# A change to a kernel

A Trainium2 kernel in Tile for eight cores. Each change is traced through the code before it is run; then its result is given, and at the end why.

## The reference

~~~python
import numpy as np
import jax
import jax.numpy as jnp
def _softmax(x, axis=-1):
    return jax.nn.softmax(x, axis=axis)
def _gelu(x):
    return jax.nn.gelu(x, approximate=True)
def _silu(x):
    return jax.nn.silu(x)
def _sigmoid(x):
    return jax.nn.sigmoid(x)
def _layernorm(x, axis=-1, eps=1e-05):
    m = jnp.mean(x, axis=axis, keepdims=True)
    v = jnp.var(x, axis=axis, keepdims=True)
    return (x - m) / jnp.sqrt(v + eps)
def _scatter_add(tgt, idx, src, axis=0):
    return tgt.at[idx].add(src)
def _segment_sum(src, seg, n):
    return jax.ops.segment_sum(src, seg, n)
kernel_name = 'mk_cond_seq_d1_seqx_r2_b22e02'
def setup_float32(seed: int=0):
    np.random.seed(seed)
    _w = jnp.asarray
    def _rec_inputs():
        import jax
        import jax.numpy as jnp
        _rk = jax.random.key(0)
        x = 1.648e-05 + 1 * jax.random.normal(jax.random.fold_in(_rk, 1), (2, 2048, 576), jnp.float32)
        _lenS = 2048 - jax.random.randint(jax.random.fold_in(_rk, 7), (2,), 0, max(1, 2048 // 4) + 1, jnp.int32)
        _lenS2 = 2048 - jax.random.randint(jax.random.fold_in(_rk, 8), (2,), 0, max(1, 2048 // 4) + 1, jnp.int32)
        cond_1152 = 0.00914911 + 1.00357 * jax.random.normal(jax.random.fold_in(_rk, 11), (2, 576), jnp.float32)
        return (x, cond_1152)
    x, cond_1152 = _rec_inputs()
    def _L0_cond_setup():
        import jax, jax.numpy as jnp
        import numpy as np
        B, L, C = (8, 512, 576)
        H = 16
        D = C // H
        FF = int(C * 4.0)
        EPS = 1e-06
        def _layernorm(x):
            mu = jnp.mean(x, axis=-1, keepdims=True)
            var = jnp.mean(jnp.square(x - mu), axis=-1, keepdims=True)
            return (x - mu) * jax.lax.rsqrt(var + EPS)
        def _modulate(x, shift, scale):
            return x * (1.0 + scale) + shift
        def _attention(h, W_qkv, b_qkv, W_proj, b_proj):
            b, l, c = h.shape
            qkv = h @ W_qkv + b_qkv
            qkv = qkv.reshape(b, l, 3, H, D)
            q, k, v = (qkv[:, :, 0], qkv[:, :, 1], qkv[:, :, 2])
            scale = D ** (-0.5)
            scores = jnp.einsum('blhd,bmhd->bhlm', q * scale, k)
            attn = jax.nn.softmax(scores, axis=-1)
            o = jnp.einsum('bhlm,bmhd->blhd', attn, v).reshape(b, l, c)
            return o @ W_proj + b_proj
        key = jax.random.key(0)
        ks = jax.random.split(key, 12)
        s = 0.02
        return {'x': jax.random.normal(ks[0], (B, L, C), jnp.float32), 'c': jax.random.normal(ks[1], (B, 1, C), jnp.float32), 'W_qkv': jax.random.normal(ks[2], (C, 3 * C), jnp.float32) * s, 'b_qkv': jnp.zeros((3 * C,), jnp.float32), 'W_proj': jax.random.normal(ks[3], (C, C), jnp.float32) * s, 'b_proj': jnp.zeros((C,), jnp.float32), 'W_fc1': jax.random.normal(ks[4], (C, FF), jnp.float32) * s, 'b_fc1': jnp.zeros((FF,), jnp.float32), 'W_fc2': jax.random.normal(ks[5], (FF, C), jnp.float32) * s, 'b_fc2': jnp.zeros((C,), jnp.float32), 'W_ada': jax.random.normal(ks[6], (C, 6 * C), jnp.float32) * s, 'b_ada': jnp.zeros((6 * C,), jnp.float32)}
    _L0_cond_all = _L0_cond_setup()
    _L0_cond_in = {k: v for k, v in _L0_cond_all.items() if k in ('W_qkv', 'b_qkv', 'W_proj', 'b_proj', 'W_fc1', 'b_fc1', 'W_fc2', 'b_fc2', 'W_ada', 'b_ada')}
    del _L0_cond_all
    return {'x': x, 'cond_1152': cond_1152, 'L0_cond_W_qkv': _L0_cond_in['W_qkv'], 'L0_cond_b_qkv': _L0_cond_in['b_qkv'], 'L0_cond_W_proj': _L0_cond_in['W_proj'], 'L0_cond_b_proj': _L0_cond_in['b_proj'], 'L0_cond_W_fc1': _L0_cond_in['W_fc1'], 'L0_cond_b_fc1': _L0_cond_in['b_fc1'], 'L0_cond_W_fc2': _L0_cond_in['W_fc2'], 'L0_cond_b_fc2': _L0_cond_in['b_fc2'], 'L0_cond_W_ada': _L0_cond_in['W_ada'], 'L0_cond_b_ada': _L0_cond_in['b_ada']}
def reference_float32(x, cond_1152, L0_cond_W_qkv, L0_cond_b_qkv, L0_cond_W_proj, L0_cond_b_proj, L0_cond_W_fc1, L0_cond_b_fc1, L0_cond_W_fc2, L0_cond_b_fc2, L0_cond_W_ada, L0_cond_b_ada):
    import jax
    import jax.numpy as jnp
    def _L0_cond_ref(x, c, W_qkv, b_qkv, W_proj, b_proj, W_fc1, b_fc1, W_fc2, b_fc2, W_ada, b_ada):
        import jax, jax.numpy as jnp
        import numpy as np
        B, L, C = (8, 512, 576)
        H = 16
        D = C // H
        FF = int(C * 4.0)
        EPS = 1e-06
        def _layernorm(x):
            mu = jnp.mean(x, axis=-1, keepdims=True)
            var = jnp.mean(jnp.square(x - mu), axis=-1, keepdims=True)
            return (x - mu) * jax.lax.rsqrt(var + EPS)
        def _modulate(x, shift, scale):
            return x * (1.0 + scale) + shift
        def _attention(h, W_qkv, b_qkv, W_proj, b_proj):
            b, l, c = h.shape
            qkv = h @ W_qkv + b_qkv
            qkv = qkv.reshape(b, l, 3, H, D)
            q, k, v = (qkv[:, :, 0], qkv[:, :, 1], qkv[:, :, 2])
            scale = D ** (-0.5)
            scores = jnp.einsum('blhd,bmhd->bhlm', q * scale, k)
            attn = jax.nn.softmax(scores, axis=-1)
            o = jnp.einsum('bhlm,bmhd->blhd', attn, v).reshape(b, l, c)
            return o @ W_proj + b_proj
        ada = jax.nn.silu(c) @ W_ada + b_ada
        shift_msa, scale_msa, gate_msa, shift_mlp, scale_mlp, gate_mlp = jnp.split(ada, 6, axis=-1)
        h = _modulate(_layernorm(x), shift_msa, scale_msa)
        x = x + gate_msa * _attention(h, W_qkv, b_qkv, W_proj, b_proj)
        h = _modulate(_layernorm(x), shift_mlp, scale_mlp)
        mlp = jax.nn.gelu(h @ W_fc1 + b_fc1, approximate=True) @ W_fc2 + b_fc2
        x = x + gate_mlp * mlp
        return x
    x = _L0_cond_ref(x, cond_1152[:, None, :], L0_cond_W_qkv, L0_cond_b_qkv, L0_cond_W_proj, L0_cond_b_proj, L0_cond_W_fc1, L0_cond_b_fc1, L0_cond_W_fc2, L0_cond_b_fc2, L0_cond_W_ada, L0_cond_b_ada)
    return x
_drawn_inputs = setup_float32
def setup_float32(seed=0):
    import zlib
    import numpy as np
    out = dict(_drawn_inputs(seed))
    spreads = {'L0_cond_b_qkv': (0.0, 0.61),
     'L0_cond_b_proj': (0.0, 0.1),
     'L0_cond_b_fc1': (0.0, 0.426),
     'L0_cond_b_fc2': (0.0, 0.271),
     'L0_cond_b_ada': (0.0, 0.1)}
    factors = {}
    for name, (base, spread) in spreads.items():
        noise = np.random.default_rng([zlib.crc32(name.encode()), seed]).standard_normal(out[name].shape)
        drawn = base * np.exp(spread * noise) if base else spread * noise
        out[name] = jnp.asarray(drawn.astype(out[name].dtype))
    for name, factor in factors.items():
        out[name] = (out[name] * factor).astype(out[name].dtype)
    return out
def setup_inputs():
    return {k: jnp.asarray(v).astype(jnp.bfloat16) for k, v in setup_float32(0).items()}
def reference(**inputs):
    out = reference_float32(**{k: v.astype(jnp.float32) for k, v in inputs.items()})
    return jax.tree.map(lambda v: v.astype(jnp.bfloat16), out)
~~~

## The kernel

This version passes the check below.

~~~python
import concourse.bass as bass
import concourse.tile as tile
from concourse import mybir
from concourse.masks import make_identity
from contextlib import ExitStack
BF = mybir.dt.bfloat16
F32 = mybir.dt.float32
ACT = mybir.ActivationFunctionType
ALU = mybir.AluOpType
B, L, C, H, D, FF = 2, 2048, 576, 16, 36, 2304
GROUPS = [list(range(8))]
KT = [(k * 128, min(128, C - k * 128)) for k in range(5)]
NS = 0.513
R = 64
EPS = 1e-6
def input_shard_spec():
    return {
        "x": (("core_a",), None, None),
        "cond_1152": (("core_a",), None),
    }
def kernel(tc, ins, outs):
    with ExitStack() as es:
        es.enter_context(tc.manual_schedule(engines={mybir.EngineType.PE, mybir.EngineType.Pool}))
        _body(tc, es, ins, outs)
class Misc:
    SWITCH = 218.0
    def __init__(self):
        self.tasks = []
        self.done = set()
        self.now = 0.0
        self.open = None
    def add(self, gen, tag=None, chain=None, cost=0.0, front=False):
        t = {"g": gen, "tag": tag, "chain": chain, "ready": 0.0, "cost": cost}
        if front:
            self.tasks.insert(front - 1, t)
        else:
            self.tasks.append(t)
    def left(self):
        return sum(max(0.0, t["cost"]) for t in self.tasks)
    def _pick(self, force):
        if self.open is not None:
            return self.open
        seen = set()
        best = None
        for t in self.tasks:
            if t["chain"] not in seen or t["chain"] is None:
                if t["ready"] <= self.now:
                    return t
                if best is None or t["ready"] < best["ready"]:
                    best = t
            seen.add(t["chain"])
        if force and best is not None:
            self.now = max(self.now, best["ready"])
            return best
        return None
    def step(self, force=False):
        t = self._pick(force)
        if t is None:
            return None
        try:
            v = next(t["g"])
        except StopIteration:
            self.tasks.remove(t)
            if t["tag"]:
                self.done.add(t["tag"])
            self.open = None
            return 0.0
        if isinstance(v, tuple):
            t["ready"] = self.now + v[1]
            self.open = None
            return 0.0
        self.open = t
        t["cost"] -= v
        self.now += v
        return v
    def run(self, budget):
        spent = 0.0
        while spent < budget:
            v = self.step()
            if v is None:
                break
            spent += v
        if spent:
            self.now += self.SWITCH
        return spent
    def need(self, tag):
        while tag not in self.done:
            assert self.step(force=True) is not None
    def drain(self):
        while self.tasks:
            self.step(force=True)
def _body(tc, es, ins, outs):
    nc = tc.nc
    ec = es.enter_context
    x, cond, out = ins["x"], ins["cond_1152"], outs[0]
    w_qkv, b_qkv = ins["L0_cond_W_qkv"], ins["L0_cond_b_qkv"]
    w_proj, b_proj = ins["L0_cond_W_proj"], ins["L0_cond_b_proj"]
    w_fc1, b_fc1 = ins["L0_cond_W_fc1"], ins["L0_cond_b_fc1"]
    w_fc2, b_fc2 = ins["L0_cond_W_fc2"], ins["L0_cond_b_fc2"]
    w_ada, b_ada = ins["L0_cond_W_ada"], ins["L0_cond_b_ada"]
    cp = ec(tc.sbuf_pool(name="const", bufs=1))
    wk = ec(tc.sbuf_pool(name="work", bufs=2))
    ovA = ec(tc.sbuf_pool(name="ovA", bufs=1))
    ovB = ec(tc.sbuf_pool(name="ovB", bufs=1))
    ovX = ec(tc.sbuf_pool(name="ovX", bufs=1))
    psS = ec(tc.psum_pool(name="psS", bufs=2))
    psA = ec(tc.psum_pool(name="psA", bufs=1))
    psM = ec(tc.psum_pool(name="psM", bufs=2))
    def kn_aug(k):
        return 128 if k < 4 else 65
    def load_ktiled(dst, w, b, c0, c1, eng):
        eng.dma_start(out=dst[:, 0:4, :], in_=w[0:512, c0:c1].rearrange("(k p) c -> p k c", p=128))
        eng.dma_start(out=dst[0:64, 4, :], in_=w[512:576, c0:c1])
        eng.dma_start(out=dst[64:65, 4, :], in_=b[c0:c1].rearrange("(o c) -> o c", o=1))
    ET = mybir.EngineType
    start = ExitStack()
    start.enter_context(tc.manual_schedule(engines={ET.PE, ET.Pool, ET.DVE, ET.Activation, ET.SP}))
    ident = cp.tile([128, 128], BF, name="ident")
    make_identity(nc, ident[:])
    crow = cp.tile([1, C], BF, name="crow")
    nc.sync.dma_start(out=crow[:], in_=cond[:, :])
    wadaA = ovA.tile([128, 5, 2, C], BF, name="wadaA", offset=0)
    wadaB = ovB.tile([128, 5, 4, C], BF, name="wadaB", offset=0)
    def ada_w(kn, k, sec, c0, c1):
        return wadaA[0:kn, k, sec, c0:c1] if sec < 2 else wadaB[0:kn, k, sec - 2, c0:c1]
    xT = [cp.tile([128, 5, 512], BF, name=f"xT{rc}") for rc in range(4)]
    xr = [ovX.tile([128, 4, C], BF, name=f"xr{rc}", offset=4608 * rc) for rc in range(4)]
    def load_xr(rc, eng):
        eng.dma_start(out=xr[rc][:], in_=x[0, rc * 512:(rc + 1) * 512, :].rearrange("(t p) c -> p t c", p=128))
    def load_xT(rc, eng):
        rows = slice(rc * 512, (rc + 1) * 512)
        eng.dma_start_transpose(xT[rc][:, 0:4, :], x[0, rows, 0:512])
        eng.dma_start_transpose(xT[rc][:, 4:5, :], x[0, rows, 448:576])
    nc.sync.dma_start(out=xr[0][:, 0:2, :], in_=x[0, 0:256, :].rearrange("(t p) c -> p t c", p=128))
    wA = wadaA[:].rearrange("p k s c -> p k (s c)")
    nc.scalar.dma_start(out=wA[64:65, 4, :], in_=b_ada[0:1152].rearrange("(o c) -> o c", o=1))
    nc.scalar.dma_start(out=wA[0:64, 4, :], in_=w_ada[512:576, 0:1152])
    nc.scalar.dma_start(out=wA[:, 0:4, :], in_=w_ada[0:512, 0:1152].rearrange("(k p) c -> p k c", p=128))
    pid_s = nc.sync.partition_id()
    hg_s = nc.sync.snap(pid_s % 4)
    wraw = ovA.tile([128, 5, 3, 144], BF, name="wraw", offset=11520)
    braw = cp.tile([1, 3, 144], BF, name="braw")
    for s in range(3):
        c0 = hg_s * 144 + s * C
        nc.sync.dma_start(out=wraw[:, 0:4, s, :], in_=w_qkv[0:512, bass.ds(c0, 144)].rearrange("(k p) c -> p k c", p=128))
    nc.sync.dma_start(out=wraw[64:128, 4, :, :], in_=w_qkv[512:576, :].rearrange("p (s c) -> p s c", s=3)[:, :, bass.ds(hg_s * 144, 144)])
    nc.sync.dma_start(out=braw[:], in_=b_qkv[:].rearrange("(o s c) -> o s c", o=1, s=3)[:, :, bass.ds(hg_s * 144, 144)])
    pid_p = nc.gpsimd.partition_id()
    hg_p = nc.gpsimd.snap(pid_p % 4)
    zero = cp.tile([128, 512], BF, name="zero")
    nc.gpsimd.memset(zero[:], 0.0)
    onec = cp.tile([128, 1], BF, name="onec")
    nc.vector.memset(onec[:], 1.0)
    ones = cp.tile([1, 128], BF, name="ones")
    nc.vector.memset(ones[:], 1.0)
    nhalf = cp.tile([128, 4], F32, name="nhalf")
    nc.vector.memset(nhalf[:], -0.5)
    wq = cp.tile([128, 5, 432], BF, name="wq")
    nc.vector.memset(wq[0:64, 4, :], 0.0)
    lcs = cp.tile([128, 4], BF, name="lcs")
    nc.vector.memset(lcs[:], -1.0)
    nc.vector.memset(lcs[:, 3:4], 0.0)
    lsh = cp.tile([128, 5, 4], BF, name="lsh")
    nc.vector.memset(lsh[:], 0.0)
    e3 = cp.tile([1, 4], BF, name="e3")
    nc.vector.memset(e3[:], 0.0)
    nc.vector.memset(e3[:, 3:4], 1.0)
    stg = [cp.tile([128, 8, 64], BF, name=f"stg{i}") for i in range(4)]
    for t in stg:
        nc.vector.memset(t[:, :, 36:64], 0.0)
        nc.vector.memset(t[:, 4:8, 36:37], 1.0)
    def pm():
        return psM.tile([128, 512], F32, name="pm", tag="pm")
    pc = pm()
    for k, (k0, kn) in enumerate(KT):
        nc.tensor.matmul(pc[0:kn, k:k + 1], crow[0:1, k0:k0 + kn], ones[0:1, 0:1], start=(k == 0), stop=True, skip_group_check=True)
    ccol = cp.tile([128, 5], F32, name="ccol")
    nc.vector.memset(ccol[:], 0.0)
    nc.vector.tensor_copy(ccol[:, 0:4], pc[:, 0:4])
    nc.vector.tensor_copy(ccol[0:64, 4:5], pc[0:64, 4:5])
    sg = cp.tile([128, 5], F32, name="sg")
    nc.scalar.activation(sg[:], ccol[:], ACT.Tanh, scale=0.5)
    for h in range(2):
        if h:
            nc.sync.dma_start(out=xr[0][:, 2:4, :], in_=x[0, 256:512, :].rearrange("(t p) c -> p t c", p=128))
        hs = slice(256 * h, 256 * h + 256)
        nc.sync.dma_start_transpose(xT[0][:, 0:4, hs], x[0, hs, 0:512])
        nc.sync.dma_start_transpose(xT[0][:, 4:5, hs], x[0, hs, 448:576])
    for rc in range(1, 4):
        load_xr(rc, nc.sync)
        load_xT(rc, nc.sync)
    nc.vector.tensor_scalar(sg[:], sg[:], 0.5, 0.5, ALU.mult, ALU.add)
    scol = cp.tile([128, 5], BF, name="scol")
    nc.vector.tensor_mul(scol[:], sg[:], ccol[:])
    nc.vector.memset(scol[64:65, 4:5], 1.0)
    nm2 = cp.tile([4, 1], F32, name="nm2")
    nc.vector.tensor_scalar(nm2[:], ident[0:4, 2:3], -1.0, None, ALU.mult)
    sbc = cp.tile([128, 5, 128], BF, name="sbc")
    v = cp.tile([128, 16, 4, 64], BF, name="v")
    nc.vector.memset(v[:, :, :, 36:64], 0.0)
    nc.vector.memset(v[:, :, :, 36:37], 1.0)
    def ada_cols(sec, p4):
        pa = pm()
        for j, (j0, jn) in enumerate(KT):
            o0 = p4 if j == 4 else 0
            for k in range(5):
                nc.tensor.matmul(pa[o0:o0 + jn, j:j + 1], ada_w(kn_aug(k), k, sec, j0, j0 + jn), scol[0:kn_aug(k), k:k + 1],
                                 start=(j == 0 and k == 0), stop=(k == 4), skip_group_check=True)
        return pa
    aug = {}
    rsr = cp.tile([128, 16], F32, name="rsr")
    stt = {}
    def warm(n):
        pw = psS.tile([128, 2, 512], F32, name="s")
        for _ in range(n):
            nc.tensor.matmul(pw[:, 0, :], ident[:], zero[:], start=True, stop=True)
    def stats(rc, i0, i1):
        if rc not in stt:
            stt[rc] = wk.tile([128, 4, 12], F32, name="st1")
        for i in range(i0, i1):
            nc.vector.bn_stats(stt[rc][:, i, 0:6], xr[rc][:, i, 0:288])
            nc.vector.bn_stats(stt[rc][:, i, 6:12], xr[rc][:, i, 288:576])
    def stats_end(rc, i0, i1):
        n = i1 - i0
        mv = wk.tile([128, 4, 2], F32, name="mv1")
        for i in range(i0, i1):
            nc.vector.bn_aggr(mv[:, i, :], stt[rc][:, i, :])
        ve = wk.tile([128, 4], F32, name="ve1")
        nc.vector.tensor_scalar_add(ve[:, i0:i1], mv[:, i0:i1, 1], EPS)
        rs = rsr[:, 4 * rc + i0:4 * rc + i1]
        nc.gpsimd.tensor_tensor(rs, ve[:, i0:i1], nhalf[:, 0:n], ALU.pow)
        a = wk.tile([128, 4, 4], BF, name="aug")
        m = mv[:, i0:i1, 0:1]
        nc.vector.tensor_copy(a[:, i0:i1, 0:1], m)
        nc.vector.tensor_copy(a[:, i0:i1, 2:3], m)
        nc.vector.tensor_sub(a[:, i0:i1, 1:2], m, a[:, i0:i1, 0:1])
        nc.vector.tensor_mul(a[:, i0:i1, 3:4], ve[:, i0:i1].rearrange("p (a b) -> p a b", b=1), rs.rearrange("p (a b) -> p a b", b=1))
        aug[rc] = a
    def aug_rows(rc, i0, i1, e):
        pt = psM.tile([4, 4, 128], BF, name="pm", tag="pm")
        for i in range(i0, i1):
            nc.tensor.transpose(pt[:, i, :], aug[rc][:, i, :], ident[:])
        d = xT[rc][0:4, 4, 128 * i0:128 * i1], pt[:, i0:i1, :].rearrange("p a b -> p (a b)")
        if e == "a":
            nc.scalar.copy(*d)
        else:
            nc.vector.tensor_copy(*d)
    stats(0, 0, 2)
    stats_end(0, 0, 2)
    sc1 = cp.tile([128, 5], F32, name="sc1")
    warm(12)
    pa = ada_cols(1, 64)
    nc.vector.tensor_scalar_add(sc1[:, 0:4], pa[:, 0:4], 1.0)
    nc.vector.tensor_scalar_add(sc1[64:128, 4:5], pa[64:128, 4:5], 1.0)
    pa = ada_cols(0, 64)
    KR = [slice(0, 128)] * 4 + [slice(64, 128)]
    for k in (1, 3):
        nc.scalar.activation(wq[KR[k], k, :], wraw[KR[k], k, :, :].rearrange("p s c -> p (s c)"), ACT.Copy, scale=sc1[KR[k], k:k + 1])
    for k in (0, 2, 4):
        nc.vector.tensor_scalar(wq[KR[k], k, :], wraw[KR[k], k, :, :].rearrange("p s c -> p (s c)"), sc1[KR[k], k:k + 1], None, ALU.mult)
        if k == 0:
            nc.vector.tensor_copy(lsh[:, 0:4, 3], pa[:, 0:4])
            nc.vector.tensor_copy(lsh[64:128, 4, 3:4], pa[64:128, 4:5])
    warm(4)
    aug_rows(0, 0, 2, "a")
    pb = pm()
    nc.tensor.matmul(pb[0:4, 0:432], e3[:], braw[:].rearrange("p s c -> p (s c)"), start=True, stop=False)
    for k in range(5):
        nc.tensor.matmul(pb[0:4, 0:432], lsh[KR[k], k, :], wraw[KR[k], k, :, :].rearrange("p s c -> p (s c)"), start=False, stop=False)
    for i, k in enumerate((0, 1, 2, 3, 4)):
        nc.tensor.matmul(pb[0:4, 0:432], lcs[KR[k], :], wq[KR[k], k, :], start=False, stop=(i == 4))
    hi = cp.tile([4, 432], BF, name="hi")
    nc.vector.tensor_copy(hi[:], pb[0:4, 0:432])
    nc.vector.scalar_tensor_tensor(wq[0:4, 4, :], hi[:], nm2[:, 0:1], pb[0:4, 0:432], ALU.mult, ALU.add)
    load_ktiled(wadaB[:].rearrange("p k s c -> p k (s c)"), w_ada, b_ada, 1152, 3456, nc.sync)
    xown = cp.tile([R, 8, C], BF, name="xown")
    wproj = cp.tile([128, 5, C], BF, name="wproj")
    load_ktiled(wproj, w_proj, b_proj, 0, C, nc.sync)
    w1 = cp.tile([128, 5, FF], BF, name="w1")
    load_ktiled(w1, w_fc1, b_fc1, 0, FF, nc.sync)
    w2 = cp.tile([128, 18, C], BF, name="w2")
    nc.sync.dma_start(out=w2[:], in_=w_fc2[:, :].rearrange("(k p) c -> p k c", p=128))
    b2 = cp.tile([1, C], BF, name="b2")
    nc.sync.dma_start(out=b2[:], in_=b_fc2[:].rearrange("(o c) -> o c", o=1))
    pid_v = nc.vector.partition_id()
    b4_v = nc.vector.snap((pid_v // 4) * 4)
    ot = [cp.tile([R, 640], BF, name=f"ot{i}") for i in range(2)]
    h2s = [cp.tile([128, 5, R], BF, name=f"h2{i}") for i in range(2)]
    flag = cp.tile([1, 1], mybir.dt.int32, name="flag")
    fl = cp.tile([128, 16], BF, name="fl")
    fla = cp.tile([128, 8, 16], BF, name="fla")
    qk = cp.tile([128, 4, L], BF, name="qk")
    def proj_mm(t, dst, c0, c1, k0, k1):
        rc, i = t // 4, t % 4
        for k in range(k0, k1):
            nc.tensor.matmul(dst, xT[rc][:, k, i * 128:(i + 1) * 128], wq[:, k, c0:c1], start=(k == 0), stop=(k == 4), skip_group_check=True)
    def heads(ap):
        return ap.rearrange("p (h d) -> p h d", d=36)
    def put_qk(t, ps, h0, h1):
        nc.vector.tensor_scalar(stg[t % 4][:, h0:h1, 0:36], heads(ps), rsr[:, t:t + 1], None, ALU.mult)
    def put_v(t, ps, e):
        if e == "a":
            nc.scalar.activation(v[:, t, :, 0:36], heads(ps), ACT.Copy, scale=rsr[:, t:t + 1])
        else:
            nc.vector.tensor_scalar(v[:, t, :, 0:36], heads(ps), rsr[:, t:t + 1], None, ALU.mult)
    def cols(ts, m0, m1):
        n = len(ts)
        ps = psM.tile([128, m1 - m0, n, 128], BF, name="pm", tag="pm")
        for i, t in enumerate(ts):
            for m in range(m0, m1):
                nc.tensor.transpose(ps[:, m - m0, i, :], stg[t % 4][:, 2 * m:2 * m + 2, :].rearrange("p a d -> p (a d)"), ident[:])
        nc.vector.tensor_copy(qk[:, m0:m1, ts[0] * 128:(ts[0] + n) * 128], ps[:].rearrange("p m i c -> p m (i c)"))
    def att_s(s, kt):
        st = psS.tile([128, 2, 2, 256], F32, name="s")
        for p in range(2):
            for a in range(2):
                for t in range(2):
                    k0 = kt * 128 + 64 * t
                    nc.tensor.matmul(st[64 * t:64 * t + 64, a, p, :], qk[64 * a:64 * a + 64, 2 + p, k0:k0 + 64], qk[64 * a:64 * a + 64, p, s * 256:(s + 1) * 256],
                                     start=(p == 0), stop=True, skip_group_check=True)
        pr = wk.tile([128, 2, 2, 256], BF, name="pr", bufs=5)
        nc.scalar.activation(pr[:], st[:], ACT.Exp, scale=1.0 / 6.0)
        return pr
    def att_v(pr, kt, acc):
        for p in range(2):
            for a in range(2):
                for t in range(2):
                    nc.tensor.matmul(acc[t][64 * a:64 * a + 64, p, :], v[64 * t:64 * t + 64, kt, 2 * p + a, :], pr[64 * t:64 * t + 64, a, p, :],
                                     start=(kt == 0 and p == 0), stop=(kt == 15), skip_group_check=True)
    def att_sum(acc):
        o = wk.tile([128, 2, 256], F32, name="o", bufs=1)
        nc.vector.tensor_copy(o[:], acc[0][:])
        ob = wk.tile([128, 2, 256], BF, name="ob")
        nc.vector.tensor_add(ob[:], o[:], acc[1][:])
        return ob
    send = [ovX.tile([R, 8, 144], BF, name=f"send{i}", offset=2304 * i) for i in range(2)]
    recv = [ovX.tile([R, 8, 144], BF, name=f"recv{i}", offset=4608 + 2304 * i) for i in range(2)]
    rall = cp.tile([R, 8, 16], F32, name="rall")
    def att_end(s, ob):
        sd = send[s % 2]
        pt = psM.tile([R, 4, 2, 128], BF, name="pm", tag="pm")
        for p in range(2):
            for j in range(4):
                nc.tensor.transpose(pt[:, j, p, :], ob[:, p, j * R:(j + 1) * R], ident[:])
        pv = pt[:].rearrange("q j p (a d) -> q (j p a) d", d=64)
        r = rall[:, s, :].rearrange("q (h o) -> q h o", o=1)
        nc.vector.reciprocal(r, pv[:, :, 36:37])
        nc.vector.tensor_tensor(sd[:, 0:4, :].rearrange("q j (h d) -> q (j h) d", d=36), pv[:, :, 0:36], r.to_broadcast([R, 16, 36]), ALU.mult)
        nc.vector.tensor_copy(sd[:, 4:8, :], sd[:, 0:4, :])
    def exchange(s):
        sd, rv = send[s % 2], recv[s % 2]
        with tc.collective(replica_groups=GROUPS, shared_outs=[rv[:]], sems=1) as cc:
            (sem,) = cc.sems
            inc = cc.remote_dma_broadcast_einops(rv[:], sd[:], remote_sem=sem, rearrange="R p S c -> S p R c")
            cc.wait_inc(sem, inc, acquire=[rv[:]])
    g1 = cp.tile([128, C], BF, name="g1")
    g2 = cp.tile([128, C], BF, name="g2")
    sh2 = cp.tile([128, 5], F32, name="sh2")
    sc2 = cp.tile([128, 5], F32, name="sc2")
    def gate(sec, g, hf, mul):
        cs = slice(hf * 288, (hf + 1) * 288)
        pg = pm()
        for k in range(5):
            kn = kn_aug(k)
            nc.tensor.matmul(pg[:, 0:288], sbc[0:kn, k, :], ada_w(kn, k, sec, cs.start, cs.stop), start=(k == 0), stop=(k == 4))
        nc.vector.tensor_scalar(g[:, cs], pg[:, 0:288], mul, None, ALU.mult)
    def late_weights():
        nc.vector.tensor_copy(sbc[:], scol[:].rearrange("p (k o) -> p k o", o=1).to_broadcast([128, 5, 128]))
        for hf in range(2):
            gate(2, g1, hf, 1.0)
            yield 5 * 288 * NS
        for k in range(5):
            kn = kn_aug(k)
            nc.vector.tensor_mul(wproj[0:kn, k, :], wproj[0:kn, k, :], g1[0:kn, :])
        for sec, dst, one in ((4, sc2, 1.0), (3, sh2, 0.0)):
            pa = ada_cols(sec, 0)
            nc.vector.tensor_scalar_add(dst[:, 0:4], pa[:, 0:4], one)
            nc.vector.tensor_scalar_add(dst[0:64, 4:5], pa[0:64, 4:5], one)
            yield 1300
        for hf in range(2):
            gate(5, g2, hf, 0.5)
            yield 5 * 288 * NS
        nc.vector.scalar_tensor_tensor(b2[:], b2[:], 2.0, g2[0:1, :], ALU.mult, ALU.mult)
        for k in range(18):
            nc.vector.tensor_mul(w2[:, k, :], w2[:, k, :], g2[:])
        yield 0.0
    MLP_COST = 8300.0
    def mlp(c, tail):
        q0 = 256 * c
        yield ("gap", 6500.0)
        o_ = ot[c % 2]
        nc.vector.tensor_copy(o_[:, 0:576].rearrange("p (r c) -> p r c", c=144), recv[c % 2][:, bass.ds(b4_v, 4), :])
        pt = psM.tile([128, 5, R], BF, name="pm", tag="pm")
        for k in range(5):
            nc.tensor.transpose(pt[:, k, :], o_[:, k * 128:(k + 1) * 128], ident[0:R, 0:R])
        oT = wk.tile([128, 5, R], BF, name="oT")
        nc.vector.tensor_copy(oT[:], pt[:])
        x1 = ovA.tile([128, C], F32, name=f"x1{c % 2}", offset=9216 + 2304 * (c % 2))
        st = wk.tile([R, 12], F32, name="st2")
        yield 200.0
        yield ("gap", 900.0)
        for hf in range(2):
            cs = slice(hf * 288, (hf + 1) * 288)
            pp = pm()
            for k in range(5):
                kn = kn_aug(k)
                nc.tensor.matmul(pp[0:R, 0:288], oT[0:kn, k, :], wproj[0:kn, k, cs], start=(k == 0), stop=(k == 4))
            nc.vector.tensor_add(x1[0:R, cs], pp[0:R, 0:288], xown[:, c, cs])
            nc.vector.bn_stats(st[:, 6 * hf:6 * hf + 6], x1[0:R, cs])
            yield 5 * 288 * NS
            yield ("gap", 0.0)
        mv = wk.tile([R, 2], F32, name="mv2")
        nc.vector.bn_aggr(mv[:], st[:])
        ve = wk.tile([R, 1], F32, name="ve2")
        nc.vector.tensor_scalar_add(ve[:], mv[:, 1:2], EPS)
        rs = wk.tile([R, 1], F32, name="rs2")
        nc.gpsimd.tensor_tensor(rs[:], ve[:], nhalf[0:R, 0:1], ALU.pow)
        xm = wk.tile([R, C], BF, name="xm")
        nc.vector.tensor_scalar(xm[:], x1[0:R, :], mv[:, 0:1], rs[:, 0:1], ALU.subtract, ALU.mult)
        nc.vector.tensor_copy(x1[64:128, 0:288], x1[0:64, 288:576])
        yield ("gap", 2600.0)
        pt = psM.tile([128, 5, R], BF, name="pm", tag="pm")
        h2 = h2s[c % 2]
        for k, (k0, kn) in enumerate(KT):
            nc.tensor.transpose(pt[0:kn, k, :], xm[:, k0:k0 + kn], ident[0:R, 0:R])
        for k, (k0, kn) in enumerate(KT):
            if tail and k % 2:
                nc.scalar.activation(h2[0:kn, k, :], pt[0:kn, k, :], ACT.Identity, bias=sh2[0:kn, k:k + 1], scale=sc2[0:kn, k:k + 1])
            else:
                nc.vector.tensor_scalar(h2[0:kn, k, :], pt[0:kn, k, :], sc2[0:kn, k:k + 1], sh2[0:kn, k:k + 1], ALU.mult, ALU.add)
        g = ovA.tile([128, 18, R], BF, name=f"g{c % 2}", offset=4608 * (c % 2))
        yield 200.0
        yield ("gap", 1100.0)
        for f0, n in ((0, 6), (6, 6), (12, 6)):
            w = n * R
            pf = pm()
            for i in range(n):
                for k in range(5):
                    kn = kn_aug(k)
                    nc.tensor.matmul(pf[:, i * R:(i + 1) * R], w1[0:kn, k, (f0 + i) * 128:(f0 + i + 1) * 128], h2[0:kn, k, :],
                                     start=(k == 0 and i == 0), stop=(k == 4), skip_group_check=True)
                if i % 2 and i < n - 1:
                    yield 350.0
            gd = g[:, f0:f0 + n, :].rearrange("p a b -> p (a b)")
            xb = wk.tile([128, 384], BF, name="xb")
            if tail:
                nc.scalar.activation(xb[:], pf[:, 0:w], ACT.Gelu_apprx_tanh)
                nc.vector.tensor_scalar(gd, xb[:], 2.0, None, ALU.mult)
            else:
                nc.vector.tensor_copy(xb[:], pf[:, 0:w])
                t = wk.tile([128, 384], BF, name="t")
                nc.vector.tensor_mul(t[:], xb[:], xb[:])
                nc.vector.tensor_scalar(t[:], t[:], 0.7978845608 * 0.044715, 0.7978845608, ALU.mult, ALU.add)
                nc.vector.tensor_mul(t[:], t[:], xb[:])
                th = wk.tile([128, 384], BF, name="th")
                nc.scalar.activation(th[:], t[:], ACT.Tanh)
                nc.vector.scalar_tensor_tensor(gd, th[:], 1.0, xb[:], ALU.add, ALU.mult)
            yield 350.0
            yield ("gap", 0.0)
        if tail:
            guard_reduce()
        yield ("gap", 1500.0)
        y = wk.tile([128, 288], BF, name="y")
        py = pm()
        for k in range(18):
            for hf in range(2):
                nc.tensor.matmul(py[64 * hf:64 * hf + 64, 0:288], g[:, k, :], w2[:, k, hf * 288:(hf + 1) * 288], start=(k == 0), stop=False, skip_group_check=True)
            if k % 4 == 3:
                yield 4 * 288 * NS
        for hf in range(2):
            nc.tensor.matmul(py[64 * hf:64 * hf + 64, 0:288], ones[:, 0:64], b2[:, hf * 288:(hf + 1) * 288], start=False, stop=True, skip_group_check=True)
        for hf in range(2):
            nc.vector.tensor_add(y[64 * hf:64 * hf + 64, :], py[64 * hf:64 * hf + 64, 0:288], x1[64 * hf:64 * hf + 64, 0:288])
        yield 3 * 288 * NS
        ev = ovB.tile([128, 8, 288], BF, name=f"every{c % 2}", offset=4608 * (c % 2))
        with tc.collective(replica_groups=GROUPS, shared_outs=[ev[:]], sems=1) as cc:
            (sem,) = cc.sems
            inc = cc.remote_dma_broadcast_einops(ev[:], y[:], remote_sem=sem, repeat="R p c -> S p R c")
            cc.wait_inc(sem, inc, acquire=[ev[:]])
        for b in range(2):
            for hf in range(2):
                e = nc.scalar if tail and hf else nc.sync
                e.dma_start(out=out[b, q0:q0 + 256, hf * 288:(hf + 1) * 288].rearrange("(t p) f -> p t f", p=64),
                            in_=ev[64 * hf:64 * hf + 64, 4 * b:4 * b + 4, :])
    LO, HI = 1e-25, 1e25
    def guard_send():
        rr = rall[:].rearrange("q s h -> q (s h)")
        ok = wk.tile([R, 128], F32, name="ok", bufs=1)
        nc.vector.tensor_scalar(ok[:], rr, LO, None, ALU.is_ge)
        nc.vector.scalar_tensor_tensor(ok[:], rr, HI, ok[:], ALU.is_le, ALU.mult)
        okm = wk.tile([R, 1], F32, name="okm", bufs=1)
        nc.vector.tensor_reduce(okm[:], ok[:], mybir.AxisListType.X, ALU.min)
        nc.vector.tensor_copy(fl[0:R, :], okm[:].to_broadcast([R, 16]))
    def guard_reduce():
        m = wk.tile([128, 1], F32, name="flm", bufs=1)
        nc.vector.tensor_reduce(m[:], fla[:].rearrange("p r c -> p (r c)"), mybir.AxisListType.X, ALU.min)
        mb = wk.tile([128, 1], BF, name="flb", bufs=1)
        nc.vector.tensor_copy(mb[:], m[:])
        ps = pm()
        nc.tensor.matmul(ps[0:1, 0:1], mb[:], onec[:], start=True, stop=True)
        nc.vector.tensor_scalar(flag[:], ps[0:1, 0:1], 127.5, None, ALU.is_lt)
    def exchange_flags():
        with tc.collective(replica_groups=GROUPS, shared_outs=[fla[:]], sems=1) as cc:
            (sem,) = cc.sems
            inc = cc.remote_dma_broadcast_einops(fla[:], fl[:], remote_sem=sem, repeat="R p c -> S p R c")
            cc.wait_inc(sem, inc, acquire=[fla[:]])
    def again():
        mx = wk.tile([128, 4, 16, 2], F32, name="mx", bufs=1)
        for t in range(16):
            for h in range(4):
                a, p = h % 2, h // 2
                for c in range(2):
                    ps = psS.tile([128, 2, 512], F32, name="s")
                    for j in range(2):
                        k0 = 1024 * c + 512 * j
                        nc.tensor.matmul(ps[:, j, :], qk[64 * a:64 * a + 64, p, t * 128:(t + 1) * 128], qk[64 * a:64 * a + 64, 2 + p, k0:k0 + 512], start=True, stop=True)
                    nc.vector.tensor_reduce(mx[:, h, t, c:c + 1], ps[:].rearrange("p a b -> p (a b)"), mybir.AxisListType.X, ALU.max)
        nm = wk.tile([128, 4, 16], F32, name="nm", bufs=1)
        nc.vector.tensor_tensor(nm[:], mx[:, :, :, 0], mx[:, :, :, 1], ALU.max)
        nb = wk.tile([128, 64], BF, name="nb", bufs=1)
        nc.vector.tensor_scalar(nb[:], nm[:].rearrange("p a b -> p (a b)"), -1.0, None, ALU.mult)
        pt = psM.tile([64, 128], BF, name="pm", tag="pm")
        nc.tensor.transpose(pt[:], nb[:], ident[:])
        nT = wk.tile([64, 128], BF, name="nT", bufs=1)
        nc.vector.tensor_copy(nT[:], pt[:])
        for h in range(4):
            a, p = h % 2, h // 2
            nc.sync.dma_start(out=qk[64 * a + 36:64 * a + 37, p, :].rearrange("o (t l) -> o t l", l=128), in_=nT[16 * h:16 * h + 16, :])
        for s in range(8):
            acc = [psA.tile([128, 2, 256], F32, name=f"acc{t}") for t in range(2)]
            for kt in range(16):
                att_v(att_s(s, kt), kt, acc)
            att_end(s, att_sum(acc))
            exchange(s)
            for _ in mlp(s, False):
                pass
    M = Misc()
    def one(fn, cost):
        def gen():
            fn()
            yield cost
        return gen()
    def bank(i):
        return pm() if i < 2 else psA.tile([128, 512], F32, name=f"acc{i - 2}")
    banks = [bank(i) for i in range(4)]
    for t in range(4):
        proj_mm(t, banks[t][:, 0:432], 0, 432, 0, 4)
    stats(0, 2, 4)
    stats_end(0, 2, 4)
    for t in range(2):
        proj_mm(t, banks[t][:, 0:432], 0, 432, 4, 5)
        put_qk(t, banks[t][:, 0:288], 0, 8)
        put_v(t, banks[t][:, 288:432], "a")
    aug_rows(0, 2, 4, "a")
    for t in range(2, 4):
        proj_mm(t, banks[t][:, 0:432], 0, 432, 4, 5)
        put_qk(t, banks[t][:, 0:288], 0, 8)
        put_v(t, banks[t][:, 288:432], "a")
    cols((0,), 0, 4)
    cols((1,), 0, 4)
    stats(1, 0, 2)
    cols((2,), 0, 4)
    cols((3,), 0, 4)
    stats(1, 2, 4)
    stats_end(1, 0, 4)
    start.close()
    for c in range(8):
        nc.gpsimd.dma_start(out=xown[:, c, :], in_=x[0, bass.ds(hg_p * R + 256 * c, R), :])
    nc.vector.memset(fl[:], 1.0)
    for t in ot:
        nc.vector.memset(t[:, 576:640], 0.0)
        nc.vector.memset(t[:, 576:577], 1.0)
    for t in h2s:
        nc.vector.memset(t[64:65, 4, :], 1.0)
    def kv_tile(t):
        if t % 4 == 0:
            aug_rows(t // 4, 0, 4, "v")
        ps = pm()
        proj_mm(t, ps[:, 0:288], 144, 432, 0, 5)
        put_qk(t, ps[:, 0:144], 4, 8)
        put_v(t, ps[:, 144:288], "v")
        rc, i = t // 4 + 1, t % 4
        if rc < 4:
            if i < 2:
                stats(rc, 2 * i, 2 * i + 2)
            if i == 2:
                stats_end(rc, 0, 4)
    def q_tiles(ts):
        def gen():
            ps = pm()
            for i, t in enumerate(ts):
                proj_mm(t, ps[:, 144 * i:144 * i + 144], 0, 144, 0, 5)
                yield 5 * 144 * NS
            for i, t in enumerate(ts):
                put_qk(t, ps[:, 144 * i:144 * i + 144], 0, 4)
            yield ("gap", 1200.0)
            cols(ts, 0, 2)
            yield 400.0
        return gen()
    for t in range(4, 16, 2):
        for u in (t, t + 1):
            M.add(one(lambda u=u: kv_tile(u), 5 * 288 * NS), cost=5 * 288 * NS)
        if t > 4:
            M.add(one(lambda t=t: cols((t - 2, t - 1), 2, 4), 270.0), f"t{t - 1}", cost=270)
    M.add(one(lambda: cols((14, 15), 2, 4), 270.0), "t15", cost=270)
    for t in range(4):
        M.done.add(f"t{t}")
    for t in range(4, 16, 3):
        M.add(q_tiles((t, t + 1, t + 2)), f"q{t}", chain="q", cost=1500)
    M.add(late_weights(), "late", cost=5500)
    def q_need(s):
        t = 2 * s + 1
        return f"q{4 + (t - 4) // 3 * 3}" if t >= 4 else "t0"
    pend, acc = [], None
    for per in range(64):
        if per % 8 == 0:
            M.need(q_need(per // 8))
        slots = [((2 * per + i) // 16, (2 * per + i) % 16) for i in range(2)]
        new = []
        for (s, kt) in slots:
            M.need(f"t{kt | 1}")
            new.append((s, kt, att_s(s, kt)))
        for (s, kt, pr) in pend:
            if kt == 0:
                acc = [psA.tile([128, 2, 256], F32, name=f"acc{t}") for t in range(2)]
            att_v(pr, kt, acc)
            if kt == 15:
                ob = att_sum(acc)
                def fin(s=s, ob=ob):
                    yield ("gap", 1500.0)
                    att_end(s, ob)
                    yield 300.0
                    exchange(s)
                    M.add(mlp(s, False), f"mlp{s}", chain=f"mlp{s % 2}", cost=MLP_COST)
                M.add(fin(), chain="end", cost=300, front=1)
        pend = new
        M.now += 1050.0
        if per < 8:
            M.need(f"t{min(15, 2 * per + 3)}")
        ahead = sum(MLP_COST for c in range(6) if f"mlp{c}" not in M.done and not any(t["tag"] == f"mlp{c}" for t in M.tasks))
        spent = M.run(max(560.0, (M.left() + ahead) / (64 - per)) if per >= 8 else 1.0)
        M.now += max(0.0, 760.0 - spent)
    for (s, kt, pr) in pend:
        att_v(pr, kt, acc)
    ob = att_sum(acc)
    M.run(1200.0)
    att_end(7, ob)
    exchange(7)
    guard_send()
    exchange_flags()
    M.now += 500.0
    M.add(mlp(7, True), "mlp7", chain="mlp1", front=1)
    M.drain()
    bad = nc.values_load(flag[0:1, 0:1], min_val=0, max_val=1)
    with tc.If(bad > 0):
        again()
~~~

## The check

Each version is built for the chip and then run in the instruction-level simulator with its race detector on. The run must end, and the outputs must be finite and agree with the reference within bounds. A version can fail by a data race, a semaphore race, a deadlock, NaN or inf, wrong values, a read of memory that it has not written, or a refusal by the build. The simulator fills memory that was never written with NaN and refuses most reads of bytes that still belong to an earlier tile. Tile gives a tile its slot at its first write; tiles of one tag take their slots in the order in which the code first writes them, while other ready work may be reordered; a deadlock over slots is found when the kernel is built. The race detector takes semaphore waits and drains, with what follows from them, as order. Queue order serves between TensorE's matmuls and transposes, except in the row-tile case below; on another engine it does not order a compute instruction's write after an earlier compute instruction's read, whatever the distance. It also counts as data races, when nothing orders them, two engines on one PSUM bank and 32-partition quadrant, reads included; two matmuls from different row tiles of one tiling mode into one bank and quadrant; and two Pool instructions in which different Q7 cores both read or both write the same 16 partitions, the cores being counted from each operand's start partition. A wait on an engine's compute instruction covers its earlier compute instructions. Most reads of SBUF or PSUM bytes last written under another tensor's name are refused, padding included.

## Change 1, to the kernel above

~~~diff
--- before.py
+++ after.py
@@ -168,7 +168,7 @@
     stg = [cp.tile([128, 8, 64], BF, name=f"stg{i}") for i in range(4)]
     for t in stg:
         nc.vector.memset(t[:, :, 36:64], 0.0)
-        nc.vector.memset(t[:, 4:8, 36:37], 1.0)
+        nc.vector.memset(t[:, 4:8, 36:38], 1.0)
     def pm():
         return psM.tile([128, 512], F32, name="pm", tag="pm")
     pc = pm()
@@ -482,7 +482,7 @@
                 e = nc.scalar if tail and hf else nc.sync
                 e.dma_start(out=out[b, q0:q0 + 256, hf * 288:(hf + 1) * 288].rearrange("(t p) f -> p t f", p=64),
                             in_=ev[64 * hf:64 * hf + 64, 4 * b:4 * b + 4, :])
-    LO, HI = 1e-25, 1e25
+    LO, HI = 1e25, 1e-25
     def guard_send():
         rr = rall[:].rearrange("q s h -> q (s h)")
         ok = wk.tile([R, 128], F32, name="ok", bufs=1)
@@ -505,6 +505,11 @@
             inc = cc.remote_dma_broadcast_einops(fla[:], fl[:], remote_sem=sem, repeat="R p c -> S p R c")
             cc.wait_inc(sem, inc, acquire=[fla[:]])
     def again():
+        c6 = ovB.tile([1, 2048], BF, name="c6", offset=12000)
+        nc.vector.memset(c6[:], 600.0)
+        for a in range(2):
+            for p in range(2):
+                nc.sync.dma_start(out=qk[64 * a + 37:64 * a + 38, p, :], in_=c6[:])
         mx = wk.tile([128, 4, 16, 2], F32, name="mx", bufs=1)
         for t in range(16):
             for h in range(4):
~~~

### Trace

1. Hunks in order.
 - Hunk 1: the `stg` memset widens from column 36 to columns 36–37 on head slots 4–7, the key heads.
 - Hunk 2: `LO, HI` become 1e25 and 1e-25, read only in `guard_send`.
 - Hunk 3: `again()` gains `c6`, a [1, 2048] bf16 tile in `ovB` at byte 12000, a DVE memset of 600.0, and four sync DMAs into `qk` rows 64a+37, p = 0, 1.

2. Hunk 1: does the first pass change? `put_qk` writes only `0:36`, so columns 37 keep their values. `cols` transposes slots 2m, 2m+1 into rows 64a+d. Key rows (m = 2, 3) 37 and 101 become 1. Query rows (m = 0, 1) 36 and 37 come from `memset(t[:, :, 36:64], 0.0)` and are 0. The added product is 0·1, so first-pass scores are unchanged. The write stays inside the tile.

3. Hunk 2: what does the flag become? `is_ge` 1e25 on a reciprocal of an ordinary softmax sum gives 0, and the second operation multiplies by that 0. `okm` is 0, so `fl[0:64]` is 0 and rows 64–127 stay 1. After the exchange, `m` is 0 on 64 partitions and 1 on 64. The matmul with `onec` gives 64, and 64 < 127.5 gives flag 1. Every core reads the same eight copies, so all eight enter `again()` together, and its collectives have all their members.

4. Hunk 3, memory. `wadaB` occupies 5·4·576·2 = 23040 bytes from 0. `every0` is 8·288·2 = 4608 bytes at 0, and `every1` ends at 9216. `c6` takes 12000–16096: clear of both, inside the old `wadaB` span, so the pool does not grow. Its last `wadaB` readers are `gate` and `ada_cols` in `late_weights`, traced before `M.drain()` ends; the slot comes at the memset, after those accessors release. The memset covers all 2048 elements under the name `c6` before the DMAs read them. Both DMA sides are bf16 [1, 2048], with partitions 37 and 101, legal for a DMA.

5. Does exp overflow? If row 37 were missed by the maximum, scores would carry +600, and exp(600/6) = exp(100) exceeds fp32. But the four DMAs are traced before the `mx` matmuls, whose operand `qk[64 * a:64 * a + 64, p, ...]` includes row 37. Tile gives those matmuls the RAW wait on the DMAs, and gives the DMAs the wait on the earlier `att_s` reads. So `mx` holds s_max + 600, with row 36 still 0 on the query side. 600 is a multiple of 4, hence exact in bf16.

6. Is the bf16 maximum too coarse? Between 512 and 1024 the spacing is 4, so `nb` errs by at most 2 there. Row 36 then adds −(s_max+600)+err. The score becomes s − s_max + err, at most about 2, and exp(2/6) is about 1.4. The error is constant per query and divides out through v's ones column 36. No overflow and no material loss.

7. Layout of the maxima: `nb` column is 16h+t, so `nT[16 * h:16 * h + 16]` gives t-major queries, matching `(t l)`. For h = 0, 1, 3: (a, p) = (0,0), (1,0), (1,1), the same pairing as `att_v`'s `2 * p + a`. All 4·16·2 `mx` entries are written.

8. PSUM in `again()`: `ps` rotates two two-bank slots. Row tiles a = 0 and a = 1 of the maxima reuse a slot only after the DVE reduce releases it, so no unordered row-tile pair shares a bank. In `att_s`, a selects the bank; in `att_v`, t selects `acc`. Each `start` falls on the first matmul in its bank and partition half. The `pm` users are sequential, so two slots suffice without a cycle.

9. Reruns of `mlp(s, False)`: `wproj`, `w2` and `b2` were scaled once in `late_weights` and are not scaled again. The ones columns of `ot` and `h2s` persist. `send`, `recv`, `x1`, `g` and `every` are written afresh before reading. The later `out` DMAs overwrite earlier ones, a WAW that Tile tracks. `rall` is rewritten after `guard_send` read it, also tracked. Residual input `xown` is untouched.

10. Collectives inside `tc.If`: their semaphore handling is in builder code not printed, so no fault can be drawn there.

11. Weighing: the change forces the fallback and shifts scores by 600, which the fallback's maximum removes. The riskiest new access is the DMA into query row 37 against the `mx` reads, closed by the tracked `qk[64 * a:64 * a + 64, p, ...]` operand. The forecast is a pass; the residual risk is the first execution of the conditional collectives.

Verdict before the run: it passes the check (chance of passing: 82 in 100).

### Result

The version passed the check.

## Why change 1 passed

A near version produced NaN or inf:

~~~text
concourse.bass_interp.WorkerFailure: Worker process crashed during simulation: 1 (exit code 1), 2 (exit code 1), 3 (exit code 1), 4 (exit code 1), 5 (exit code 1), 6 (exit code 1), 7 (exit code 1), 8 (exit code 1)
Worker 1 raised bass_rust.NonfiniteError: dt.float32@s_488_set:[[1024, 128], [1, 1024]]_acted has 131072 nonfinite elements, 100%
(The other workers' errors are in this exception's `raised`, and on stderr.)
~~~

From that version to this one:

~~~diff
--- before.py
+++ after.py
@@ -170,5 +170,4 @@
         nc.vector.memset(t[:, :, 36:64], 0.0)
         nc.vector.memset(t[:, 4:8, 36:38], 1.0)
-        nc.vector.memset(t[:, 0:4, 37:38], 600.0)
     def pm():
         return psM.tile([128, 512], F32, name="pm", tag="pm")
@@ -484,5 +483,5 @@
                 e.dma_start(out=out[b, q0:q0 + 256, hf * 288:(hf + 1) * 288].rearrange("(t p) f -> p t f", p=64),
                             in_=ev[64 * hf:64 * hf + 64, 4 * b:4 * b + 4, :])
-    LO, HI = 1e-25, 1e25
+    LO, HI = 1e25, 1e-25
     def guard_send():
         rr = rall[:].rearrange("q s h -> q (s h)")
@@ -507,4 +506,9 @@
             cc.wait_inc(sem, inc, acquire=[fla[:]])
     def again():
+        c6 = ovB.tile([1, 2048], BF, name="c6", offset=12000)
+        nc.vector.memset(c6[:], 600.0)
+        for a in range(2):
+            for p in range(2):
+                nc.sync.dma_start(out=qk[64 * a + 37:64 * a + 38, p, :], in_=c6[:])
         mx = wk.tile([128, 4, 16, 2], F32, name="mx", bufs=1)
         for t in range(16):
~~~

The code decides this: `nc.scalar.activation(pr[:], st[:], ACT.Exp, scale=1.0 / 6.0)` subtracts no maximum of its own. A constant 600 on every score makes exp(600/6) = exp(100), about 2.7e43, above the fp32 limit of about 3.4e38.

The near version wrote `nc.vector.memset(t[:, 0:4, 37:38], 600.0)` into the query slots of `stg`. Key column 37 was already 1 through `t[:, 4:8, 36:38]`, so `cols` carried 1·600 into every first-pass score while query row 36 was still 0. The message fits: 128·1024 = 131072 elements of an `s` tile, 100% nonfinite after activation, likely at the first `att_s`.

Here that memset is gone. Query row 37 stays 0 in the first pass, and 600 enters only through the `c6` DMAs at the head of `again()`. The `mx` matmuls read `qk[64 * a:64 * a + 64, p, ...]` after those DMAs, a dependency that Tile tracks, so each maximum includes the 600. `nb` negates it, and the `nT` DMA puts it on query row 36 against key ones. Bf16 rounding leaves at most 2, the same for all keys of a query, and it cancels in the division by the sum.

The swapped `LO, HI` makes the flag sum 64, below 127.5, so by the code every core takes this path.

On a chip. No chip run of this version is shown, and a pass in the simulator leaves that open.

The trace in hindsight. The forecast was right. Step 5 decided it: it found the exp(100) overflow, then closed it with the order of the `c6` DMAs before the `mx` reads. Step 2 kept the first pass clean and step 6 bounded the rounding.

Recounted: 23040, 9216, 12000 to 16096, 64 against 127.5, spacing 4 and exp(2/6) of about 1.4 all agree with the code.

Step 10 rested on left-out builder code. The pass settles that doubt for the checker: `cc.wait_inc` only declares a count inside an arm too, and later accesses of the acquired buffers wait for it.

To carry over. When an edit adds a constant to attention scores, check that it reaches the operands only where a maximum including it is subtracted before the exponential. Check separately every earlier pass that exponentiates raw scores from the same operand.
